# A change to a kernel

A Trainium2 kernel in raw Bass. Each change is traced through the code before it is run; then its result is given, and at the end why.

## The inputs

From the reference program:

~~~python
kernel_name = 'mk_prb_d4_jaxref_r8_78a222'
~~~

The reference program's inputs, by name, type and shape:

~~~text
L0_attn_x: float32 [2, 1024, 128]
L0_attn_Wq: float32 [128, 128]
L0_attn_bq: float32 [128]
L0_attn_Wdown: float32 [128, 32]
L0_attn_bdown: float32 [32]
L0_attn_Wup: float32 [32, 256]
L0_attn_bup: float32 [256]
L0_attn_Wout: float32 [128, 128]
L0_attn_bout: float32 [128]
L0_ffn_Ws: float32 [128, 8]
L0_ffn_bs: float32 [8]
L0_ffn_Wg: float32 [8, 128, 344]
L0_ffn_Wu: float32 [8, 128, 344]
L0_ffn_Wd: float32 [8, 344, 128]
L1_attn_W_in: float32 [128, 512]
L1_attn_conv_k: float32 [4, 128, 256]
L1_attn_conv_b: float32 [256]
L1_attn_W_x: float32 [256, 96]
L1_attn_W_dt: float32 [64, 256]
L1_attn_b_dt: float32 [256]
L1_attn_A_log: float32 [256, 16]
L1_attn_D: float32 [256]
L1_attn_W_out: float32 [256, 128]
L1_ffn_Wg: float32 [128, 16]
L1_ffn_w1: float32 [16, 128, 512]
L1_ffn_w2: float32 [16, 512, 128]
L2_attn_W_qkv: float32 [128, 384]
L2_attn_b_qkv: float32 [384]
L2_attn_W_proj: float32 [128, 128]
L2_attn_b_proj: float32 [128]
L2_ffn_gate_w: float32 [32, 128]
L2_ffn_w1: float32 [32, 128, 96]
L2_ffn_w3: float32 [32, 128, 96]
L2_ffn_w2: float32 [32, 96, 128]
L2_ffn_e_bias: float32 [32]
L3_attn_w_q: float32 [128, 1024]
L3_attn_w_k: float32 [128, 1024]
L3_attn_w_v: float32 [128, 1024]
L3_attn_w_o: float32 [1024, 128]
L3_ffn_hasher_w: float32 [32, 128]
L3_ffn_keys: float32 [32, 32]
L3_ffn_values_down: float32 [32, 128, 32]
L3_ffn_values_up: float32 [32, 32, 128]
L3_ffn_scale: float32 [1]
~~~

## The kernel

This version passes the check below. Parts that the changes do not touch are left out, as marked.

~~~python
from contextlib import ExitStack
import numpy as np
import concourse.bass as bass
from concourse import mybir
F32 = mybir.dt.float32
BF16 = mybir.dt.bfloat16
U32 = mybir.dt.uint32
ALU = mybir.AluOpType
ACT = mybir.ActivationFunctionType
AX = mybir.AxisListType
P = 128
D = 128
B = 2
T = 1024
NT = B * T
TILES = NT // P
CH = 512
# ... lines 18 to 22 left out
    def __init__(self, sem, base=0):
        self.sem, self.base, self.n = sem, base, 0
# ... lines 25 to 30 left out
class Tensors:
    pass
# ... lines 33 to 39 left out
    s.sb = lambda name, shape, dt=F32: s.ctx.enter_context(nc.sbuf_tensor(name + tag, shape, dt))
    def sem(name):
        handle = s.ctx.enter_context(nc.semaphore(name + tag))
        if g is not None:
            g.used.append(handle)
        return handle
    s.sem = sem
    s.used = []
    return s
def clear_semaphores(nc, semaphores):
    numbers = sorted(sem.num for sem in semaphores)
    with nc.Block() as block:
        @block.gpsimd
        def _(pool):
            while numbers:
                first = last = numbers.pop(0)
                while numbers and numbers[0] <= last + 1:
                    last = numbers.pop(0)
# ... lines 58 to 61 left out
        loaded = s.sem("setup_loaded")
# ... lines 63 to 74 left out
def residual_norm(nc, g, first, last):
    s = open_scope(nc, g)
    ps = g.ps
    with s.ctx:
# ... lines 79 to 82 left out
        xn = g.xn
        turned = s.sem("ln_turned")
# ... lines 85 to 107 left out
        def _(dve):
# ... lines 109 to 127 left out
            done.inc(nc.vector.reciprocal(rstd[:], std[:]))
            done.wait(dve)
            for i in range(TILES):
                op = nc.vector.tensor_scalar(xn[:, i, :], g.x[:, i, :], mv[:, i, 0:1], rstd[:, i:i + 1],
                                             ALU.subtract, ALU.mult)
                if i % 4 == 3:
                    op.then_inc(normed, 1)
            for q in range(0, 4, 2):
                dve.wait_ge(xturned, q + 1)
                nc.vector.tensor_copy(g.xnT[:, q * CH:(q + 1) * CH], ps[:, 4 + q, :]).then_inc(xcopied, 1)
            dve.wait_ge(xcopied, 4)
        @block.scalar
        def _(act):
            if last:
# ... lines 142 to 144 left out
            for q in range(1, 4, 2):
                act.wait_ge(xturned, q + 1)
                nc.scalar.copy(g.xnT[:, q * CH:(q + 1) * CH], ps[:, 4 + q, :]).then_inc(xcopied, 1)
def finish(nc, g, out):
    s = open_scope(nc, g)
    with s.ctx:
        stored = s.sem("x_stored")
        block = s.ctx.enter_context(nc.Block())
        @block.sync
        def _(sp):
# ... lines 155 to 163 stand in the diff
    wup = s.sb("wup", [32, 3, P])
    wdown = s.sb("wdown", [P, 32])
    bdown = s.sb("bdown", [32, 1])
    bias = s.sb("bias", [P, 5, P])
    cos = s.sb("cos", [P, T // P, HD])
# ... lines 169 to 201 stand in the diff
    outd = s.sem("hm_out")
# ... lines 203 to 337 stand in the diff
PARTS = 2
KT = T // P
def stage_heads(sp, nc, qk, Q, K, n, landed):
    b, h0 = n // 4, (n % 4) * 4
    for dst, which, terms in ((Q, 0, SPLIT_Q), (K, 1, SPLIT_K)):
        src = qk[which].rearrange("s (h j) n -> s j h n", j=HD)
        for t, part in enumerate(terms):
            sp.dma_start(dst[HD * t:HD * (t + 1), :, :],
                         src[part][:, bass.ds(h0, 4), bass.ds(b * T, T)]).then_inc(landed, 16)
def project_qkv(nc, g, qk, Vp, Q, K, landed, W, qscale, send):
    s = open_scope(nc, g)
    ps = g.ps
    with s.ctx:
        wqk = s.sb("wqk", [P, 2, P])
        bias = s.sb("qk_bias", [P, 2])
# ... lines 353 to 357 left out
        loaded = s.sem("qk_loaded")
# ... lines 359 to 369 left out
        def _(sp):
# ... lines 371 to 374 left out
            with sp.Fori(0, NCH) as c:
                for j in range(2):
                    sp.wait_ge(lo_done, c * 2 + (j + 1))
                    dst = qk[j].rearrange("s p n -> p s n")[:, :, bass.ds(c * CH, CH)]
# ... lines 379 to 428 left out
def column_softmax_attention(nc, g, qk, Vp, Q, K, landed, W, outT, part, transfer, ahead):
    s = open_scope(nc, g)
    ps = g.ps
    AV = 6
    UN = KT * QUAD
    RING = 3
    PR = 8
    with s.ctx:
# ... lines 437 to 439 left out
        total = s.sb("total", [P, PR])
        inv = s.sb("inv", [P, 2, QUAD])
# ... lines 442 to 451 left out
        invd = s.sem("ca_inverse")
# ... lines 453 to 516 left out
            def weigh(n, jt):
                pe.wait_ge(vd, n * KT + (jt + 1 + VDL))
                if jt == 0:
                    pe.wait_ge(oc, n)
                for half in range(2):
                    a, b = max(jt * P, half * CH), (half + 1) * CH
                    if a >= b:
                        continue
                    for h in range(QUAD):
                        mm = nc.tensor.matmul(ps[32 * h:32 * h + 32, AV + half, a % CH:CH], vdiv[:, jt % 2, h, :],
                                              probs[:, (jt * QUAD + h) % PR, a:b],
                                              start=(jt == 0), stop=(jt == (3 if half == 0 else KT - 1)))
                mm.then_inc(av, 1)
# ... lines 530 to 546 left out
            def exp(n, u):
                jt = u // QUAD
                act.wait_ge(mx, n * UN + (u + 1))
                if u % QUAD == 0:
                    act.wait_ge(av, n * KT + (jt - 1 + AVL))
                bank = 2 * (u % RING)
                src = ps[:, bank:bank + 2, :].rearrange("p b n -> p (b n)")[:, jt * P:T]
                nc.scalar.activation(probs[:, u % PR, jt * P:T], src, ACT.Exp, bias=negmax[:, u % PR:u % PR + 1],
                                     accum_out=total[:, u % PR:u % PR + 1]).then_inc(ex, 1)
# ... lines 556 to 601 left out
def route(nc, g, W, combT, experts, top, kind, prefetch, meanwhile=None):
    s = open_scope(nc, g)
    ps = g.ps
    E = experts
# ... lines 606 to 611 left out
        scale = s.sb("scale", [P, 1])
# ... lines 613 to 620 left out
        total = s.sb("total", [P, TILES])
        inv = s.sb("inv", [P, TILES])
        rest = s.sb("rest", [P, TILES, E])
        parts = s.sb("parts", [P, TILES, 3, E], BF16)
        loaded = s.sem("rt_loaded")
# ... lines 626 to 632 left out
        turned = s.sem("rt_turned")
# ... lines 634 to 638 left out
        ALL = 16 * len(tiles)
# ... lines 640 to 743 left out
def gated_experts(nc, g, W, experts, hidden, top, kind, gated=True, add=False, add_xn=False, beside=None, meanwhile=None):
# ... lines 745 to 747 left out
    ps = g.ps
    GB, UB, CB, OB = 0, 2, 4, 5
# ... lines 750 to 757 left out
        loaded = [s.sem(f"ge_loaded{k}") for k in range(pieces)]
# ... lines 759 to 774 left out
        summed = s.sem("ge_out_summed")
        side = beside(nc, g, s, W) if beside else None
# ... lines 777 to 876 left out
    ps = g.ps
# ... lines 878 to 880 left out
        xs = s.sb("xs", [P, G, B * PADT])
# ... lines 882 to 884 left out
        loaded, ALL = t.loaded, 16 * len(t.weights)
# ... lines 886 to 895 left out
        zeroed, table_cleared, sent = s.sem("si_zeroed"), s.sem("si_table_cleared"), g.rows_sent
# ... lines 897 to 994 left out
    ps = g.ps
# ... lines 996 to 1007 left out
        loaded = s.sem("ss_loaded")
# ... lines 1009 to 1015 left out
        summed = s.sem("ss_summed")
        ycopied = s.sem("ss_y_copied")
        gatedd = s.sem("ss_gated")
        outd = s.sem("ss_out")
        outc = s.sem("ss_out_copied")
# ... lines 1021 to 1146 left out
        t.loaded = s.sem("si_loaded")
# ... lines 1148 to 1165 left out
    ps = g.ps
# ... lines 1167 to 1174 left out
        less = s.sb("less", [P, TILES, ES])
# ... lines 1176 to 1183 left out
        place = s.sb("place", [P, TILES, ES])
        loc = s.sb("loc", [P, TILES])
        valid = s.sb("valid", [P, TILES])
        total = s.sb("total", [P, TILES])
        row = s.sb("row", [P, 4, TILES])
        loaded = s.sem("sr_loaded")
        product = s.sem("sr_logits")
        expd = s.sem("sr_exp")
# ... lines 1192 to 1196 left out
        ALL = 16 * len(tiles)
# ... lines 1198 to 1261 left out
    ps = g.ps
    HB, OB, TB = 0, 2, 4
    with s.ctx:
        rows = s.sb("rows", [P, ES, D])
# ... lines 1266 to 1272 left out
        turned = s.sem("se_turned")
        tcopied = s.sem("se_turned_copied")
# ... lines 1275 to 1277 left out
        expd, lnd, clipd, dud = s.sem("se_exp"), s.sem("se_ln"), s.sem("se_clipped"), s.sem("se_du")
# ... lines 1279 to 1369 left out
    ps = g.ps
    PB, TB, OB = 2, 4, 6
# ... lines 1372 to 1387 left out
        total = s.sb("total3", [P, UN])
        inv = s.sb("inv3", [P, UN])
# ... lines 1390 to 1396 left out
        MOVES = 16 * STRIDE * STRIDE
# ... lines 1398 to 1401 left out
        invd = s.sem("da_inverse")
# ... lines 1403 to 1445 left out
            def project(n, b, j, bank):
                which, c = PROJ[j]
                if j == 0:
                    pe.wait_ge(wloaded, (n // B) * 16 + 16)
                if which in "qk":
                    a = b * T + c * CH
                    mm = nc.tensor.matmul(ps[:, bank, :], w[:, "qk".index(which), :], xr[:, a:a + CH], start=True, stop=True)
                else:
                    for k in range(4):
                        rows = xr[:, b * T + (4 * c + k) * P:b * T + (4 * c + k + 1) * P]
                        mm = nc.tensor.matmul(ps[:, bank, k * P:(k + 1) * P], rows, w[:, 2, :], start=True, stop=True)
                mm.then_inc(projected, 1)
# ... lines 1458 to 1475 left out
            def turn(n, b, qt, h):
                u = 2 * qt + h
                pe.wait_ge(divd, n * UN + (u + 1))
                at_least(pe, ev_dve, n * UN + u)
                at_least(pe, ev_act, n * UN + u)
                for k in range(width(qt) // P):
                    bank, at = (TB, 0) if k == 0 else (TB + 1, k - 1)
                    mm = nc.tensor.transpose(ps[:, bank, at * P:(at + 1) * P], probs[qt % 2][h][:, k * P:(k + 1) * P], g.ident[:])
                mm.then_inc(tr, 1)
# ... lines 1485 to 1543 left out
            def exp(n, b, qt, h):
                u = 2 * qt + h
                m = width(qt)
                act.wait_ge(mxd, n * UN + (u + 1))
                at_least(act, tr, n * UN + (u - 3))
                nc.scalar.activation(probs[qt % 2][h][:, 0:m], masked[h][:, 0:m], ACT.Exp, bias=negmax[:, u:u + 1],
                                     accum_out=total[:, u:u + 1]).then_inc(ex, 1)
            def copy_turned(n, b, qt, h):
                act.wait_ge(tr, n * UN + (2 * qt + h + 1))
                at_least(act, av, n * KT + (qt - 1))
                c0, c1 = halves(qt)[0], halves(qt)[-1] + 1
                src = ps[:, TB + 1, 0:(c1 - c0) * P].rearrange("p (c r m) -> p c r m", r=STRIDE, m=RES)
                nc.scalar.copy(farT[h][:, c0:c1, :, qt, :], src).then_inc(ev_act, 1)
            def copy_out(n, b, half):
                act.wait_ge(av, n * KT + 4 * (half + 1))
                dst = outT[:, bass.ds(n // B, 1), b * T + half * CH:b * T + (half + 1) * CH].rearrange("p a n -> p (a n)")
                nc.scalar.copy(dst, ps[:, OB + half, :]).then_inc(oc, 1)
# ... lines 1561 to 1620 left out
            def copy_turned(n, b, qt, h):
                dve.wait_ge(tr, n * UN + (2 * qt + h + 1))
                at_least(dve, av, n * KT + (qt - 1))
                nc.vector.tensor_copy(ownT[qt % 2][h][:], ps[:, TB, 0:P]).then_inc(ev_dve, 1)
# ... lines 1625 to 1661 left out
def route_to_slots(nc, g, A, W, r, experts, top, kind, blocks, dispatch, prefetch, clear):
    s = open_scope(nc, g)
    ps = g.ps
    E, K = experts, top
    FILL = 1024
    MOST = NT // P
# ... lines 1668 to 1686 left out
        total = s.sb("total", [P, TILES])
# ... lines 1688 to 1690 left out
        place = s.sb("place", [P, TILES, E])
        rows = s.sb("rows", [P, K, TILES])
        steps = s.sb("steps", [P, MOST])
# ... lines 1694 to 1696 left out
        base = s.sb("base", [P, E])
        one = s.sb("one", [P, E])
        number = s.sb("number", [P, 1])
        before = s.sb("before", [P, E])
        owner = s.sb("owner", [P, 1])
        loaded = s.sem("rs_loaded")
# ... lines 1703 to 1710 left out
        turned = s.sem("rs_owner_turned")
# ... lines 1712 to 1825 left out
def block_experts(nc, g, r, w, wd, hidden, experts, blocks, dispatch, results):
    s = open_scope(nc, g)
    ps = g.ps
    XT, GU, AT, YB = 0, 1, 3, 4
    QUADS, SLOTS = blocks // 4, 4
    with s.ctx:
# ... lines 1832 to 1835 left out
        aT = s.sb("aT", [hidden, 4 * P])
        yo = s.sb("yo", [P, 2, 4, D])
        xl = [s.sem(f"be_rows_loaded{e}") for e in range(SLOTS)]
        turned = s.sem("be_rows_turned")
        tcopied = s.sem("be_rows_turned_copied")
# ... lines 1841 to 1846 left out
        ycopied = s.sem("be_out_copied")
# ... lines 1848 to 1851 left out
        rows = lambda table, n: table[n * 4 * P:(n + 1) * 4 * P, :].rearrange("(k p) d -> p k d", p=P)
# ... lines 1853 to 1915 left out
        def _(act):
            def copy_out(n):
                act.wait_ge(down, n + 1)
                if n >= 2:
                    act.wait_ge(ystored[n % 2], 16 * (n // 2))
                nc.scalar.copy(yo[:, n % 2].rearrange("p k d -> p (k d)"), ps[:, YB, :]).then_inc(ycopied, 1)
            for n in range(QUADS):
# ... lines 1923 to 1926 left out
                if n:
                    copy_out(n - 1)
            copy_out(QUADS - 1)
        @block.vector
        def _(dve):
            def copy_rows(n):
                dve.wait_ge(turned, n + 1)
                if n:
                    dve.wait_ge(up, n)
                nc.vector.tensor_copy(xT[:], ps[:, XT, :]).then_inc(tcopied, 1)
            copy_rows(0)
            for n in range(QUADS):
# ... lines 1939 to 1941 left out
                nc.vector.tensor_tensor(four(a), four(act_g), gu[:, :, :, hidden:2 * hidden], ALU.mult).then_inc(ad, 1)
# ... lines 1943 to 1947 left out
                nc.vector.tensor_copy(aT[:], ps[0:hidden, AT, :]).then_inc(acopied, 1)
def mix_and_experts(nc, g, r, W, w, wd, wloaded, hidden, experts, blocks, dispatch, results, sent, got, back):
    s = open_scope(nc, g)
    ps = g.ps
    GB, UB, XT, AT, YB = 0, 1, 2, 3, 4
    FT = -(-hidden // P)
    WIDE = FT * P
    size = lambda j: min(P, hidden - j * P)
    QUADS, SLOTS = blocks // 4, 4
# ... lines 1957 to 1965 stand in the diff
        a = s.sb("a", [P, 2, WIDE])
        aT = s.sb("aT", [P, 2, WIDE])
        yo = s.sb("yo", [P, 2, 4, D])
        xl = [s.sem(f"me_rows_loaded{e}") for e in range(SLOTS)]
        acleared = s.sem("me_hidden_cleared")
        turned = s.sem("me_rows_turned")
        tcopied = s.sem("me_rows_turned_copied")
# ... lines 1973 to 1978 left out
        ycopied = s.sem("me_out_copied")
        ystored = [s.sem(f"me_out_stored{e}") for e in range(2)]
# ... lines 1981 to 1992 stand in the diff
            for q in range(SLOTS):
                sp.dma_start(xb[:, q], rows(dispatch, q)).then_inc(xl[q], 16)
            for q in range(QUADS):
                if q + SLOTS < QUADS:
                    sp.wait_ge(turned, q + 1)
                    sp.dma_start(xb[:, q % SLOTS], rows(dispatch, q + SLOTS)).then_inc(xl[q % SLOTS], 16)
                sp.wait_ge(ycopied, q + 1)
                sp.dma_start(rows(results, q), yo[:, q % 2]).then_inc(ystored[q % 2], 16)
# ... lines 2001 to 2003 left out
        def _(pool):
            nc.gpsimd.memset(a[:, :, hidden:WIDE], 0.0).then_inc(acleared, 1)
            def fetch(first, last):
                for e in range(2):
                    pool.wait_ge(ystored[e], 16 * QUADS // 2)
                for n in range(first, last):
                    k, i = n // TILES, n % TILES
                    turn, half = n // GROUP // 2, n // GROUP % 2
                    if n % GROUP == 0 and turn:
# ... lines 2013 to 2032 stand in the diff
            def load_owners(q):
                owners[q] = nc.values_load_multi_w_load_instructions(r.owner[0:1, 4 * q:4 * q + 4], engines=[mybir.EngineType.PE],
                                                                     min_val=0, max_val=experts - 1)[1]
            def turn_rows(q):
                pe.wait_ge(xl[q % SLOTS], 16 * (q // SLOTS + 1))
                if q:
                    pe.wait_ge(tcopied, q)
                for k in range(4):
                    mm = nc.tensor.transpose(ps[:, XT, k * P:(k + 1) * P], xb[:, q % SLOTS, k], g.ident[:])
                mm.then_inc(turned, 1)
            def up_proj(n):
                q, k = n // 4, n % 4
                pe.wait_ge(tcopied, q + 1)
# ... lines 2046 to 2049 left out
                nc.tensor.matmul(ps[:, GB, 0:hidden], rowsT, w[:, 0, bass.ds(e * hidden, hidden)], start=True, stop=True).then_inc(up, 1)
                nc.tensor.matmul(ps[:, UB, 0:hidden], rowsT, w[:, 1, bass.ds(e * hidden, hidden)], start=True, stop=True).then_inc(up, 1)
            def turn_hidden(n):
# ... lines 2053 to 2055 left out
                for j in range(FT):
                    mm = nc.tensor.transpose(ps[:, AT, j * P:(j + 1) * P], a[:, n % 2, j * P:(j + 1) * P], g.ident[:])
                mm.then_inc(aturned, 1)
# ... lines 2059 to 2069 stand in the diff
            def work(n):
                q, k = n // 4, n % 4
                if n == 0:
                    pe.wait_ge(acleared, 1)
                    load_owners(0)
                    turn_rows(0)
                    up_proj(0)
                turn_hidden(n)
                if n + 1 < blocks:
                    up_proj(n + 1)
                down_proj(n)
# ... lines 2081 to 2092 stand in the diff
                act.wait_ge(up, 2 * n + 1)
                if n >= 2:
                    act.wait_ge(ad, n - 1)
                nc.scalar.activation(act_g[:, n % 2, :], ps[:, GB, 0:hidden], ACT.Silu).then_inc(silud, 1)
            def work(n):
                q, k = n // 4, n % 4
                if n == 0:
                    silu(0)
                act.wait_ge(aturned, n + 1)
                if n >= 2:
                    act.wait_ge(down, n - 1)
                nc.scalar.copy(aT[:, n % 2, :], ps[:, AT, 0:WIDE]).then_inc(acopied, 1)
                if n + 1 < blocks:
                    silu(n + 1)
                if k == 3:
# ... lines 2108 to 2120 stand in the diff
                dve.wait_ge(up, 2 * n + 2)
                dve.wait_ge(silud, n + 1)
                if n == 0:
# ... lines 2124 to 2126 left out
                nc.vector.tensor_tensor(a[:, n % 2, 0:hidden], act_g[:, n % 2, :], ps[:, UB, 0:hidden], ALU.mult).then_inc(ad, 1)
            def copy_rows(q):
                dve.wait_ge(turned, q + 1)
                if q >= 2:
                    dve.wait_ge(up, 2 * 4 * (q - 1))
                nc.vector.tensor_copy(xT[:, q % 2, :], ps[:, XT, :]).then_inc(tcopied, 1)
            def work(n):
                q, k = n // 4, n % 4
                if n == 0:
                    copy_rows(0)
                    multiply(0)
                if n + 1 < blocks:
# ... lines 2139 to 2150 stand in the diff
                for i in range(TILES):
                    if k:
                        dve.wait_ge(added, (k - 1) * TILES + i + 1)
# ... lines 2154 to 2160 stand in the diff
        added = s.sem("pc_added")
        block = s.ctx.enter_context(nc.Block())
        @block.tensor
# ... lines 2164 to 2169 left out
        def _(dve):
            for half in range(2):
                dve.wait_ge(got[half], 16 * top * TILES // 2)
            for k in range(top):
                for i in range(TILES):
                    if k:
                        dve.wait_ge(added, (k - 1) * TILES + i + 1)
                    nc.vector.scalar_tensor_tensor(g.x[:, i, :], back[:, k * TILES + i, :], r.weight[:, k, i:i + 1], g.x[:, i, :],
                                                   ALU.mult, ALU.add).then_inc(added, 1)
            dve.wait_ge(added, top * TILES)
def output_projection(nc, g, s, W, outT, terms, by_residue=False):
    OPB, OPN = 1, 3
    ps = g.ps
    wo = s.sb("op_weights", [P, terms, P])
    bo = s.sb("op_bias", [P, 1]) if "bout" in W else None
    loaded = s.sem("op_loaded")
    product = s.sem("op_product")
    stored = s.sem("op_stored")
    ALL = 32 if bo else 16
    def sync(sp):
        sp.dma_start(wo[:], W["wout"]).then_inc(loaded, 16)
        if bo:
            sp.dma_start(bo[:], W["bout"]).then_inc(loaded, 16)
    def tensor(pe):
        pe.wait_ge(loaded, ALL)
        for c in range(NCH):
            if c >= OPN:
                pe.wait_ge(stored, c - OPN + 1)
            for q in range(terms):
                mm = nc.tensor.matmul(ps[:, OPB + c % OPN, :], wo[:, q, :], outT[:, q, c * CH:(c + 1) * CH],
                                      start=(q == 0), stop=(q == terms - 1))
            mm.then_inc(product, 1)
    def scalar(act):
        act.wait_ge(loaded, ALL)
        for c in range(NCH):
            act.wait_ge(product, c + 1)
            dst, src = g.branchT[:, c * CH:(c + 1) * CH], ps[:, OPB + c % OPN, :]
            if by_residue:
                dst = dst.rearrange("p (t m r) -> p t r m", r=STRIDE, m=RES)
                src = src.rearrange("p (t r m) -> p t r m", r=STRIDE, m=RES)
            if bo:
                nc.scalar.activation(dst, src, ACT.Identity, bias=bo[:]).then_inc(stored, 1)
            else:
                nc.scalar.copy(dst, src).then_inc(stored, 1)
        act.wait_ge(stored, NCH)
    steps = Tensors()
    steps.sync, steps.tensor, steps.scalar = sync, tensor, scalar
    return steps
def program(nc, A, out, scratch, layers=(0, 1, 2, 3)):
    g = open_scope(nc)
    with g.ctx:
        g.x = g.sb("x", [P, TILES, D])
        g.xn = g.sb("xn", [P, TILES, D])
        g.xnT = g.sb("xnT", [P, NT])
        g.branchT = g.sb("branchT", [P, NT])
        g.ident = g.sb("ident", [P, P])
        g.identb = g.sb("identb", [P, P], BF16)
        g.ps = g.ctx.enter_context(nc.psum_tensor("ps", [P, 8, CH], F32))
# ... lines 2228 to 2231 left out
        dispatch0 = nc.dram_tensor("dispatch0", (BLOCKS0 * P, D), F32, kind="Internal").ap()
        results0 = nc.dram_tensor("results0", (BLOCKS0 * P, D), F32, kind="Internal").ap()
        g.rows2_sent = [g.sem(f"rows2_sent{e}") for e in range(2)]
        g.rows2_back = [g.sem(f"rows2_back{e}") for e in range(2)]
        dispatch2 = nc.dram_tensor("dispatch2", (BLOCKS2 * P, D), F32, kind="Internal").ap()
        results2 = nc.dram_tensor("results2", (BLOCKS2 * P, D), F32, kind="Internal").ap()
# ... lines 2238 to 2249 left out
def layer0(nc, g, A, scratch):
    W = weights(A, 0)
    EXPERTS, TOP, HIDDEN = 8, 2, 344
    FT = -(-HIDDEN // P)
    dispatch, results = scratch["dispatch0"], scratch["results0"]
# ... lines 2255 to 2257 left out
        r.slot = s.sb("slot", [P, TOP, TILES], U32)
# ... lines 2259 to 2283 left out
def layer2(nc, g, A, scratch):
    W = weights(A, 2)
    EXPERTS, TOP, HIDDEN = 32, 4, 96
    dispatch, results = scratch["dispatch2"], scratch["results2"]
    s = open_scope(nc, g)
    r = Tensors()
    with s.ctx:
        r.slot = s.sb("slot", [P, TOP, TILES], U32)
# ... lines 2292 to 2294 left out
        sent, got = g.rows2_sent, g.rows2_back
        GROUP = 8
        MOVES = TOP * TILES
# ... lines 2298 to 2315 left out
        with ss.ctx:
            Vp = ss.sb("Vp", [P, TILES, P])
            Q = [ss.sb(f"Q{i}", [P, QUAD, T], BF16) for i in range(2)]
            K = [ss.sb(f"K{i}", [P, QUAD, T], BF16) for i in range(2)]
# ... lines 2320 to 2345 left out
            def fetch(pool, step):
                for n in range(2 * step, 2 * step + 2) if step is not None else []:
                    k, i = n // TILES, n % TILES
                    turn, half = n // GROUP // 2, n // GROUP % 2
                    if n % GROUP == 0 and turn:
                        pool.wait_ge(got[half], 16 * GROUP * turn)
                    nc.gpsimd.indirect_dma_start(back[:, n, :], None, results,
                                                 bass.IndirectOffsetOnAxis(ap=r.slot[:, k, i:i + 1], axis=0)).then_inc(got[half], 16)
# ... lines 2354 to 2356 left out
    W = weights(A, 3)
# ... lines 2358 to 2362 left out
        gated_experts(nc, g, W, experts=32, hidden=32, top=4, kind="keys", gated=False, add=True, add_xn=True,
                      meanwhile=projection)
# ... lines 2365 to 2375 left out
    inv = (1.0 / 10000.0 ** (np.arange(0, 8, 2, dtype=f) / f(8))).astype(f)
    freqs = np.arange(T, dtype=f)[:, None] * inv[None, :]
    rows = lambda a: a.astype(f).reshape(T // P, P, 8).transpose(1, 0, 2)
# ... lines 2379 to 2387 left out
    half = lambda v: v.reshape(G, P).T
# ... lines 2389 to 2461 left out
    scratch = {"qk": nc.dram_tensor("qk_parts", (2, 3, P, NT), BF16, kind="Internal").ap(),
               "dispatch": nc.dram_tensor("dispatch", (DUMP + NT, D), F32, kind="Internal").ap(),
               "expert_out": nc.dram_tensor("expert_out", (DUMP, D), F32, kind="Internal").ap()}
# ... lines 2465 to 2473 left out
~~~

## The check

Each version is built for the chip and then run in the instruction-level simulator with its race detector on. The run must end, and the outputs must be finite and agree with the reference within bounds. A version can fail by a data race, a semaphore race, a deadlock, NaN or inf, wrong values, a read of memory that it has not written, or a refusal by the build. The simulator fills memory that was never written with NaN and refuses most reads of bytes that still belong to an earlier tile.

## Change 1, to the kernel above

~~~diff
--- before.py
+++ after.py
@@ -155,9 +155,9 @@
             sp.dma_start(out.rearrange("(i p) d -> p i d", p=P), g.x[:]).then_inc(stored, 16)
             sp.wait_ge(stored, 16)
 HEADS, HD = 16, 8
-PAIR_STEPS = 11
-def head_mixing(nc, g, s, W):
-    QB, KB = 6, 7
+LATE = 10
+def head_mixing(nc, g, s, W, late):
+    QB, KB, OB = 6, 7, 5
     ps = g.ps
     scale = float(HD) ** -0.5
     wq = s.sb("wq", [P, 2, P])
@@ -169,33 +169,38 @@
     sin = s.sb("sin", [P, T // P, HD])
     wout = s.sb("wout", [P, P])
     bout = s.sb("bout", [P, 1])
-    xs = s.sb("xs", [P, 2, P])
     lat = s.sb("lat", [32, 2, P])
-    proj = s.sb("proj", [P, 2, 5, P])
+    proj = s.sb("proj", [P, 3, 5, P])
     rc = s.sb("rc", [P, 2, 2, P])
     rs = s.sb("rs", [P, 2, 2, P])
     qk = s.sb("qk", [P, 2, 2, P])
-    prod = s.sb("prod", [P, 2, HEADS, HEADS, HD])
-    att = s.sb("att", [P, 2, HEADS, HEADS])
-    top = s.sb("top", [P, 2, HEADS])
+    prod = s.sb("prod", [P, HEADS, HEADS, HD])
+    weighed = s.sb("weighed", [P, 2, HEADS, HEADS * HD])
+    att = s.sb("att", [P, HEADS, HEADS])
+    top = s.sb("top", [P, HEADS])
     less = s.sb("less", [P, 2, HEADS, HEADS])
     prob = s.sb("prob", [P, 2, HEADS, HEADS])
-    total = s.sb("total", [P, 2, HEADS])
-    inv = s.sb("inv", [P, 2, HEADS])
-    mixed = s.sb("mixed", [P, 2, HEADS, HD])
+    total = s.sb("total", [P, HEADS])
+    inv = s.sb("inv", [P, HEADS])
+    mixed = s.sb("mixed", [P, HEADS, HD])
     norm = s.sb("norm", [P, 2, P])
     oT = s.sb("oT", [P, 2, P])
     loaded = s.sem("hm_loaded")
-    staged = s.sem("hm_x_staged")
     latd = s.sem("hm_latent")
     latc = s.sem("hm_latent_copied")
     projd = s.sem("hm_projected")
     biased = s.sem("hm_biased")
+    turnedrc = s.sem("hm_rotated_parts")
     roped = s.sem("hm_roped")
-    multp = s.sem("hm_scores_product")
-    vec = s.sem("hm_vector_steps")
+    multd = s.sem("hm_scores_product")
+    attd = s.sem("hm_scores")
+    topd = s.sem("hm_top")
+    totald = s.sem("hm_total")
+    invd = s.sem("hm_inverse")
+    lessd = s.sem("hm_less")
     expd = s.sem("hm_exp")
     wmp = s.sem("hm_weigh_product")
+    summed = s.sem("hm_weighed_summed")
     normd = s.sem("hm_normal")
     turned = s.sem("hm_turned")
     tcopied = s.sem("hm_turned_copied")
@@ -203,135 +208,124 @@
     outc = s.sem("hm_out_copied")
     tiles = dict(wq=wq, wup=wup, wdown=wdown, bdown=bdown, bias=bias, cos=cos, sin=sin, wout=wout, bout=bout)
     ALL = 16 * len(tiles)
-    VS = 14
     def sync(sp):
         for n, t in tiles.items():
             sp.dma_start(t[:], W[n]).then_inc(loaded, 16)
         sp.wait_ge(loaded, ALL)
-    def scalar(act, i, step, late):
-        if (step, late) in ((0, False), (1, False)):
-            e = step
-            act.wait_ge(projd, i * 2 + e)
-            nc.scalar.copy(xs[:, e, :], g.xnT[:, bass.ds((i * 2 + e) * P, P)]).then_inc(staged, 1)
-        if (step, late) in ((0, True), (2, False)):
-            e = step // 2
-            act.wait_ge(latd, i * 2 + e + 1)
-            nc.scalar.activation(lat[:, e, :], ps[0:32, KB, 384:512], ACT.Identity, bias=bdown[:]).then_inc(latc, 1)
-        if (step, late) in ((4, True), (6, True)):
-            e = (step - 4) // 2
-            act.wait_ge(vec, i * VS + 4 * (e + 1))
-            act.wait_ge(wmp, i * 2)
-            nc.scalar.activation(prob[:, e], less[:, e], ACT.Exp, scale=scale).then_inc(expd, 1)
-        if (step, late) in ((9, False), (10, False)):
-            e = step - 9
-            act.wait_ge(turned, i * 2 + e + 1)
-            nc.scalar.copy(oT[:, e, :], ps[:, KB, 0:P]).then_inc(tcopied, 1)
-        if (step, late) in ((9, True), (10, True)):
-            e = step - 9
-            act.wait_ge(outd, i * 2 + e + 1)
-            nc.scalar.activation(g.branchT[:, bass.ds((i * 2 + e) * P, P)], ps[:, QB, 384:512], ACT.Identity,
-                                 bias=bout[:]).then_inc(outc, 1)
-    def tensor(pe, i, step, late):
-        if (step, late) in ((0, False), (1, True)):
-            e = step
-            pe.wait_ge(staged, i * 2 + e + 1)
-            pe.wait_ge(biased, i * 2 + e)
-            if e == 0:
-                pe.wait_ge(outc, i * 2)
-            nc.tensor.matmul(ps[0:32, KB, 384:512], wdown[:], xs[:, e, :], start=True, stop=True).then_inc(latd, 1)
-            nc.tensor.matmul(ps[:, QB, 0:256], xs[:, e, :], wq[:].rearrange("p a n -> p (a n)"), start=True, stop=True)
-        if (step, late) in ((0, True), (2, True)):
-            e = step // 2
-            pe.wait_ge(latc, i * 2 + e + 1)
-            nc.tensor.matmul(ps[:, KB, 0:384], lat[:, e, :], wup[:].rearrange("p a n -> p (a n)"),
-                             start=True, stop=True).then_inc(projd, 1)
-        if (step, late) in ((9, False), (10, False)):
-            e = step - 9
-            pe.wait_ge(normd, i * 2 + e + 1)
-            nc.tensor.transpose(ps[:, KB, 0:P], norm[:, e, :], g.ident[:]).then_inc(turned, 1)
-        if (step, late) in ((9, True), (10, True)):
-            e = step - 9
-            pe.wait_ge(tcopied, i * 2 + e + 1)
-            pe.wait_ge(outc, i * 2 + e)
-            nc.tensor.matmul(ps[:, QB, 384:512], wout[:], oT[:, e, :], start=True, stop=True).then_inc(outd, 1)
-    def scores_product(e):
-        q = qk[:, e, 0, :].rearrange("p (h d) -> p h d", d=HD)[:, :, None, :].to_broadcast([P, HEADS, HEADS, HD])
-        k = qk[:, e, 1, :].rearrange("p (g d) -> p g d", d=HD)[:, None, :, :].to_broadcast([P, HEADS, HEADS, HD])
-        return nc.vector.tensor_tensor(prod[:, e], q, k, ALU.mult)
-    def weigh_product(e):
-        a = prob[:, e, :, None, :].to_broadcast([P, HEADS, HD, HEADS])
-        v = proj[:, e, 4, :].rearrange("p (g d) -> p d g", d=HD)[:, None, :, :].to_broadcast([P, HEADS, HD, HEADS])
-        dst = prod[:, e].rearrange("p h g d -> p h (g d)").rearrange("p h (d g) -> p h d g", g=HEADS)
-        return nc.gpsimd.tensor_tensor(dst, a, v, ALU.mult)
-    def rotate(pool, i):
-        if i == 0:
+    def heads(a):
+        return a.rearrange("p (h d) -> p h d", d=HD)
+    def latent(pe, t):
+        if t:
+            pe.wait_ge(biased, t)
+        rows = g.xnT[:, t * P:(t + 1) * P]
+        nc.tensor.matmul(ps[0:32, KB, 384:512], wdown[:], rows, start=True, stop=True).then_inc(latd, 1)
+        nc.tensor.matmul(ps[:, QB, 0:256], rows, wq[:].rearrange("p a n -> p (a n)"), start=True, stop=True)
+    def project(pe, t):
+        pe.wait_ge(latc, t + 1)
+        nc.tensor.matmul(ps[:, KB, 0:384], lat[:, t % 2, :], wup[:].rearrange("p a n -> p (a n)"),
+                         start=True, stop=True).then_inc(projd, 1)
+    def turn(pe, t):
+        pe.wait_ge(normd, t + 1)
+        if t:
+            pe.wait_ge(outc, t)
+        nc.tensor.transpose(ps[:, OB, 0:P], norm[:, t % 2, :], g.ident[:]).then_inc(turned, 1)
+    def out(pe, t):
+        pe.wait_ge(tcopied, t + 1)
+        nc.tensor.matmul(ps[:, OB, P:2 * P], wout[:], oT[:, t % 2, :], start=True, stop=True).then_inc(outd, 1)
+    def copy_latent(act, t):
+        act.wait_ge(latd, t + 1)
+        nc.scalar.activation(lat[:, t % 2, :], ps[0:32, KB, 384:512], ACT.Identity, bias=bdown[:]).then_inc(latc, 1)
+    def exp(act, t):
+        act.wait_ge(lessd, t + 1)
+        if t >= 2:
+            act.wait_ge(wmp, t - 1)
+        nc.scalar.activation(prob[:, t % 2], less[:, t % 2], ACT.Exp, scale=scale).then_inc(expd, 1)
+    def copy_turned(act, t):
+        act.wait_ge(turned, t + 1)
+        nc.scalar.copy(oT[:, t % 2, :], ps[:, OB, 0:P]).then_inc(tcopied, 1)
+    def copy_out(act, t):
+        act.wait_ge(outd, t + 1)
+        nc.scalar.activation(g.branchT[:, t * P:(t + 1) * P], ps[:, OB, P:2 * P], ACT.Identity, bias=bout[:]).then_inc(outc, 1)
+    def rotate(engine, ops, t):
+        engine.wait_ge(biased, t + 1)
+        if t >= 2:
+            engine.wait_ge(multd, t - 1)
+        where = t % (T // P)
+        c = cos[:, where:where + 1, :].to_broadcast([P, HEADS, HD])
+        sn = sin[:, where:where + 1, :].to_broadcast([P, HEADS, HD])
+        for j in range(2):
+            ops.tensor_tensor(heads(rc[:, t % 2, j, :]), heads(proj[:, t % 3, 2 * j, :]), c, ALU.mult)
+            last = ops.tensor_tensor(heads(rs[:, t % 2, j, :]), heads(proj[:, t % 3, 2 * j + 1, :]), sn, ALU.mult)
+        last.then_inc(turnedrc, 1)
+        engine.wait_ge(turnedrc, t + 1)
+        ops.tensor_tensor(qk[:, t % 2], rc[:, t % 2], rs[:, t % 2], ALU.add).then_inc(roped, 1)
+    def rotate_pool(pool, t):
+        if t == 0:
             pool.wait_ge(loaded, ALL)
-        for e in range(2):
-            n = (i * 2 + e) * 2
-            pool.wait_ge(biased, i * 2 + e + 1)
-            where = (i * 2 + e) % (T // P)
-            c = cos[:, where:where + 1, :].to_broadcast([P, HEADS, HD])
-            sn = sin[:, where:where + 1, :].to_broadcast([P, HEADS, HD])
-            v = lambda t: t.rearrange("p (h d) -> p h d", d=HD)
-            for j in range(2):
-                nc.gpsimd.tensor_tensor(v(rc[:, e, j, :]), v(proj[:, e, 2 * j, :]), c, ALU.mult)
-                last = nc.gpsimd.tensor_tensor(v(rs[:, e, j, :]), v(proj[:, e, 2 * j + 1, :]), sn, ALU.mult)
-            last.then_inc(roped, 1)
-            pool.wait_ge(roped, n + 1)
-            if i:
-                pool.wait_ge(multp, i * 2 + e - 1)
-            nc.gpsimd.tensor_tensor(qk[:, e], rc[:, e], rs[:, e], ALU.add).then_inc(roped, 1)
-    def weigh(pool, i):
-        for e in range(2):
-            pool.wait_ge(expd, i * 2 + e + 1)
-            weigh_product(e).then_inc(wmp, 1)
-    def add_bias(dve, i, e):
-        dve.wait_ge(projd, i * 2 + e + 1)
-        dve.wait_ge(wmp, i * 2)
-        nc.vector.tensor_tensor(proj[:, e, 0:2, :], ps[:, QB, 0:256].rearrange("p (a n) -> p a n", a=2), bias[:, 0:2, :], ALU.add)
-        nc.vector.tensor_tensor(proj[:, e, 2:5, :], ps[:, KB, 0:384].rearrange("p (a n) -> p a n", a=3), bias[:, 2:5, :],
+        if t < late:
+            rotate(pool, nc.gpsimd, t)
+    def weigh(pool, t):
+        pool.wait_ge(expd, t + 1)
+        if t >= 2:
+            pool.wait_ge(summed, t - 1)
+        a = prob[:, t % 2, :, None, :].to_broadcast([P, HEADS, HD, HEADS])
+        v = proj[:, t % 3, 4, :].rearrange("p (g d) -> p d g", d=HD)[:, None, :, :].to_broadcast([P, HEADS, HD, HEADS])
+        nc.gpsimd.tensor_tensor(weighed[:, t % 2].rearrange("p h (d g) -> p h d g", g=HEADS), a, v, ALU.mult).then_inc(wmp, 1)
+    def add_bias(dve, t):
+        dve.wait_ge(projd, t + 1)
+        if t >= 3:
+            dve.wait_ge(wmp, t - 2)
+        nc.vector.tensor_tensor(proj[:, t % 3, 0:2, :], ps[:, QB, 0:256].rearrange("p (a n) -> p a n", a=2), bias[:, 0:2, :], ALU.add)
+        nc.vector.tensor_tensor(proj[:, t % 3, 2:5, :], ps[:, KB, 0:384].rearrange("p (a n) -> p a n", a=3), bias[:, 2:5, :],
                                 ALU.add).then_inc(biased, 1)
-    def vector(dve, i, step, late):
-        base = i * VS
-        for e in range(2):
-            n = base + 4 * e
-            if (step, late) == (2 * e, True):
-                add_bias(dve, i, e)
-            if (step, late) == (3 + 2 * e, False):
-                dve.wait_ge(roped, (i * 2 + e + 1) * 2)
-                dve.wait_ge(vec, base)
-                scores_product(e).then_inc(multp, 1)
-            if (step, late) == (3 + 2 * e, True):
-                dve.wait_ge(multp, i * 2 + e + 1)
-                nc.vector.tensor_reduce(att[:, e].rearrange("p h g -> p (h g)"), prod[:, e].rearrange("p h g d -> p (h g) d"),
-                                        AX.X, ALU.add).then_inc(vec, 1)
-            if (step, late) == (4 + 2 * e, False):
-                dve.wait_ge(vec, n + 1)
-                nc.vector.tensor_reduce(top[:, e], att[:, e], AX.X, ALU.max).then_inc(vec, 1)
-                dve.wait_ge(vec, n + 2)
-                nc.vector.tensor_tensor(less[:, e], att[:, e], top[:, e, :, None].to_broadcast([P, HEADS, HEADS]),
-                                        ALU.subtract).then_inc(vec, 2)
-        for e in range(2):
-            n = base + 8 + 3 * e
-            if (step, late) == (6 + 2 * e, True):
-                dve.wait_ge(expd, i * 2 + e + 1)
-                nc.vector.tensor_reduce(total[:, e], prob[:, e], AX.X, ALU.add).then_inc(vec, 1)
-            if (step, late) == (7 + 2 * e, True):
-                dve.wait_ge(vec, n + 1)
-                nc.vector.reciprocal(inv[:, e], total[:, e]).then_inc(vec, 1)
-                dve.wait_ge(wmp, i * 2 + e + 1)
-                nc.vector.tensor_reduce(mixed[:, e].rearrange("p h d -> p (h d)"),
-                                        prod[:, e].rearrange("p h g d -> p h (g d)").rearrange("p h (d g) -> p (h d) g", g=HEADS),
-                                        AX.X, ALU.add).then_inc(vec, 1)
-            if (step, late) == (8 + 2 * e, False):
-                dve.wait_ge(vec, n + 3)
-                dve.wait_ge(turned, i * 2)
-                nc.vector.tensor_tensor(norm[:, e, :].rearrange("p (h d) -> p h d", d=HD), mixed[:, e],
-                                        inv[:, e, :, None].to_broadcast([P, HEADS, HD]), ALU.mult).then_inc(normd, 1)
-    steps = Tensors()
-    steps.sync, steps.tensor, steps.scalar, steps.vector, steps.rotate, steps.weigh = sync, tensor, scalar, vector, rotate, weigh
-    steps.loaded, steps.all_loaded, steps.out_copied = loaded, ALL, outc
-    return steps
+        if t >= late:
+            rotate(dve, nc.vector, t)
+    def scores(dve, t):
+        dve.wait_ge(roped, t + 1)
+        if t:
+            dve.wait_ge(attd, t)
+        q = heads(qk[:, t % 2, 0, :])[:, :, None, :].to_broadcast([P, HEADS, HEADS, HD])
+        k = heads(qk[:, t % 2, 1, :])[:, None, :, :].to_broadcast([P, HEADS, HEADS, HD])
+        nc.vector.tensor_tensor(prod[:], q, k, ALU.mult).then_inc(multd, 1)
+    def sum_scores(dve, t):
+        dve.wait_ge(multd, t + 1)
+        if t:
+            dve.wait_ge(lessd, t)
+        nc.vector.tensor_reduce(att[:].rearrange("p h g -> p (h g)"), prod[:].rearrange("p h g d -> p (h g) d"),
+                                AX.X, ALU.add).then_inc(attd, 1)
+    def subtract_top(dve, t):
+        dve.wait_ge(attd, t + 1)
+        nc.vector.tensor_reduce(top[:], att[:], AX.X, ALU.max).then_inc(topd, 1)
+        dve.wait_ge(topd, t + 1)
+        if t >= 2:
+            dve.wait_ge(expd, t - 1)
+        nc.vector.tensor_tensor(less[:, t % 2], att[:], top[:, :, None].to_broadcast([P, HEADS, HEADS]),
+                                ALU.subtract).then_inc(lessd, 1)
+    def sum_weighed(dve, t):
+        dve.wait_ge(expd, t + 1)
+        nc.vector.tensor_reduce(total[:], prob[:, t % 2], AX.X, ALU.add).then_inc(totald, 1)
+        dve.wait_ge(totald, t + 1)
+        if t:
+            dve.wait_ge(normd, t)
+        nc.vector.reciprocal(inv[:], total[:]).then_inc(invd, 1)
+        dve.wait_ge(wmp, t + 1)
+        nc.vector.tensor_reduce(mixed[:].rearrange("p h d -> p (h d)"),
+                                weighed[:, t % 2].rearrange("p h (d g) -> p (h d) g", g=HEADS), AX.X, ALU.add).then_inc(summed, 1)
+    def normalise(dve, t):
+        dve.wait_ge(summed, t + 1)
+        dve.wait_ge(invd, t + 1)
+        if t >= 2:
+            dve.wait_ge(turned, t - 1)
+        nc.vector.tensor_tensor(heads(norm[:, t % 2, :]), mixed[:], inv[:, :, None].to_broadcast([P, HEADS, HD]),
+                                ALU.mult).then_inc(normd, 1)
+    m = Tensors()
+    m.sync, m.loaded, m.all_loaded, m.out_copied = sync, loaded, ALL, outc
+    m.latent, m.project, m.turn, m.out = latent, project, turn, out
+    m.copy_latent, m.exp, m.copy_turned, m.copy_out = copy_latent, exp, copy_turned, copy_out
+    m.rotate, m.weigh = rotate_pool, weigh
+    m.add_bias, m.scores, m.sum_scores, m.subtract_top, m.sum_weighed, m.normalise = (
+        add_bias, scores, sum_scores, subtract_top, sum_weighed, normalise)
+    return m
 STACK = HD * len(SPLIT_Q)
 QUAD = 4
 STEPS = B * HEADS // QUAD
@@ -1957,9 +1951,9 @@
     TOP = 2
     MOVES = TOP * TILES
     GROUP = 8
-    BEGIN, END = 6, 72
+    PLACES, BEGIN = 5, 1
     with s.ctx:
-        side = head_mixing(nc, g, s, W)
+        mix = head_mixing(nc, g, s, W, LATE)
         xb = s.sb("xb", [P, SLOTS, 4, D])
         xT = s.sb("xT", [P, 2, 4 * P])
         act_g = s.sb("act_g", [P, 2, hidden])
@@ -1981,12 +1975,11 @@
         added = s.sem("me_added")
         block = s.ctx.enter_context(nc.Block())
         rows = lambda table, n: table[n * 4 * P:(n + 1) * 4 * P, :].rearrange("(k p) d -> p k d", p=P)
-        at_step = [[] for _ in range(8 * PAIR_STEPS)]
-        for n in range(blocks):
-            at_step[BEGIN + n * (END - BEGIN) // blocks].append(n)
+        blocks_at = lambda t, place: [n for n in [(t - BEGIN) * PLACES + place] if t >= BEGIN and n < blocks]
+        last_with_blocks = BEGIN + -(-blocks // PLACES)
         @block.sync
         def _(sp):
-            side.sync(sp)
+            mix.sync(sp)
             sp.wait_ge(wloaded[0], 16 * wloaded[1])
             for half in range(2):
                 sp.wait_ge(sent[half], 16 * MOVES // 2)
@@ -2013,20 +2006,23 @@
                         pool.wait_ge(got[half], 16 * GROUP * turn)
                     nc.gpsimd.indirect_dma_start(back[:, n, :], None, results,
                                                  bass.IndirectOffsetOnAxis(ap=r.slot[:, k, i:i + 1], axis=0)).then_inc(got[half], 16)
-            for i in range(TILES // 2):
-                side.rotate(pool, i)
-                if i == 0:
-                    for n in range(MOVES):
-                        tile, k = n // TOP, n % TOP
-                        turn, half = n // GROUP // 2, n // GROUP % 2
-                        if n % GROUP == 0 and turn:
-                            pool.wait_ge(sent[half], 16 * GROUP * turn)
-                        nc.gpsimd.indirect_dma_start(dispatch, bass.IndirectOffsetOnAxis(ap=r.slot[:, k, tile:tile + 1], axis=0),
-                                                     g.xn[:, tile, :], None).then_inc(sent[half], 16)
-                if i == TILES // 2 - 1:
-                    fetch(0, MOVES // 2)
-                side.weigh(pool, i)
-            fetch(MOVES // 2, MOVES)
+            mix.rotate(pool, 0)
+            for n in range(MOVES):
+                tile, k = n // TOP, n % TOP
+                turn, half = n // GROUP // 2, n // GROUP % 2
+                if n % GROUP == 0 and turn:
+                    pool.wait_ge(sent[half], 16 * GROUP * turn)
+                nc.gpsimd.indirect_dma_start(dispatch, bass.IndirectOffsetOnAxis(ap=r.slot[:, k, tile:tile + 1], axis=0),
+                                             g.xn[:, tile, :], None).then_inc(sent[half], 16)
+            fetched = 0
+            for t in range(TILES):
+                if t + 1 < TILES:
+                    mix.rotate(pool, t + 1)
+                mix.weigh(pool, t)
+                if t > last_with_blocks:
+                    until = MOVES if t == TILES - 1 else MOVES * (t - last_with_blocks) // (TILES - 1 - last_with_blocks)
+                    fetch(fetched, until)
+                    fetched = until
         @block.tensor
         def _(pe):
             owners = {}
@@ -2059,11 +2055,11 @@
             def down_proj(n):
                 q, k = n // 4, n % 4
                 pe.wait_ge(acopied, n + 1)
-                if k == 0 and q >= 2:
-                    pe.wait_ge(ycopied, q - 1)
+                if k == 0 and q:
+                    pe.wait_ge(ycopied, q)
                 e = owners[q][k]
                 for j in range(FT):
-                    mm = nc.tensor.matmul(ps[:, YB + q % 2, k * P:(k + 1) * P], aT[0:size(j), n % 2, j * P:(j + 1) * P],
+                    mm = nc.tensor.matmul(ps[:, YB, k * P:(k + 1) * P], aT[0:size(j), n % 2, j * P:(j + 1) * P],
                                           wd[0:size(j), j, bass.ds(e, 1), :].rearrange("h a d -> h (a d)"),
                                           start=(j == 0), stop=(j == FT - 1))
                 mm.then_inc(down, 1)
@@ -2081,12 +2077,24 @@
                 if k == 1 and q + 1 < QUADS:
                     load_owners(q + 1)
                     turn_rows(q + 1)
-            pe.wait_ge(side.loaded, side.all_loaded)
-            for t in range(8 * PAIR_STEPS):
-                side.tensor(pe, t // PAIR_STEPS, t % PAIR_STEPS, False)
-                for n in at_step[t]:
+            pe.wait_ge(mix.loaded, mix.all_loaded)
+            for t in range(2):
+                mix.latent(pe, t)
+                mix.project(pe, t)
+            for t in range(TILES + 2):
+                if 2 <= t:
+                    mix.turn(pe, t - 2)
+                if t + 2 < TILES:
+                    mix.latent(pe, t + 2)
+                for n in blocks_at(t, 0):
                     work(n)
-                side.tensor(pe, t // PAIR_STEPS, t % PAIR_STEPS, True)
+                if t + 2 < TILES:
+                    mix.project(pe, t + 2)
+                if 2 <= t:
+                    mix.out(pe, t - 2)
+                for place in range(1, PLACES):
+                    for n in blocks_at(t, place):
+                        work(n)
         @block.scalar
         def _(act):
             def silu(n):
@@ -2108,13 +2116,26 @@
                     act.wait_ge(down, n + 1)
                     if q >= 2:
                         act.wait_ge(ystored[q % 2], 16 * (q // 2))
-                    nc.scalar.copy(yo[:, q % 2].rearrange("p k d -> p (k d)"), ps[:, YB + q % 2, :]).then_inc(ycopied, 1)
-            act.wait_ge(side.loaded, side.all_loaded)
-            for t in range(8 * PAIR_STEPS):
-                side.scalar(act, t // PAIR_STEPS, t % PAIR_STEPS, False)
-                for n in at_step[t]:
+                    nc.scalar.copy(yo[:, q % 2].rearrange("p k d -> p (k d)"), ps[:, YB, :]).then_inc(ycopied, 1)
+            act.wait_ge(mix.loaded, mix.all_loaded)
+            for t in range(2):
+                mix.copy_latent(act, t)
+            for t in range(TILES + 2):
+                if 2 <= t:
+                    mix.copy_turned(act, t - 2)
+                if t + 2 < TILES:
+                    mix.copy_latent(act, t + 2)
+                for n in blocks_at(t, 0):
                     work(n)
-                side.scalar(act, t // PAIR_STEPS, t % PAIR_STEPS, True)
+                if 2 <= t:
+                    mix.copy_out(act, t - 2)
+                for place in range(1, 4):
+                    for n in blocks_at(t, place):
+                        work(n)
+                if t < TILES:
+                    mix.exp(act, t)
+                for n in blocks_at(t, 4):
+                    work(n)
         @block.vector
         def _(dve):
             def multiply(n):
@@ -2139,12 +2160,31 @@
                     multiply(n + 1)
                 if k == 1 and q + 1 < QUADS:
                     copy_rows(q + 1)
-            dve.wait_ge(side.loaded, side.all_loaded)
-            for t in range(8 * PAIR_STEPS):
-                side.vector(dve, t // PAIR_STEPS, t % PAIR_STEPS, False)
-                for n in at_step[t]:
+            dve.wait_ge(mix.loaded, mix.all_loaded)
+            mix.add_bias(dve, 0)
+            for t in range(TILES + 1):
+                if t + 1 < TILES:
+                    mix.add_bias(dve, t + 1)
+                for n in blocks_at(t, 0):
                     work(n)
-                side.vector(dve, t // PAIR_STEPS, t % PAIR_STEPS, True)
+                if t < TILES:
+                    mix.scores(dve, t)
+                for n in blocks_at(t, 1):
+                    work(n)
+                if t < TILES:
+                    mix.sum_scores(dve, t)
+                for n in blocks_at(t, 2):
+                    work(n)
+                if t < TILES:
+                    mix.subtract_top(dve, t)
+                for n in blocks_at(t, 3):
+                    work(n)
+                if t:
+                    mix.sum_weighed(dve, t - 1)
+                for n in blocks_at(t, 4):
+                    work(n)
+                if t:
+                    mix.normalise(dve, t - 1)
             for half in range(2):
                 dve.wait_ge(got[half], 16 * MOVES // 2)
             for k in range(TOP):
@@ -2154,7 +2194,7 @@
                     nc.vector.scalar_tensor_tensor(g.x[:, i, :], back[:, k * TILES + i, :], r.weight[:, k, i:i + 1], g.x[:, i, :],
                                                    ALU.mult, ALU.add).then_inc(added, 1)
             dve.wait_ge(added, TOP * TILES)
-            dve.wait_ge(side.out_copied, TILES)
+            dve.wait_ge(mix.out_copied, TILES)
 def project_and_combine(nc, g, r, back, projection, got, top):
     s = open_scope(nc, g)
     with s.ctx:
~~~

### Trace

1. The diff, in order.
- Header of `head_mixing`: `PAIR_STEPS` becomes `LATE = 10`, and the new `OB = 5` is a PSUM bank.
- Tiles: `xs` goes, `proj` gets 3 slots, `prod` gets one, `weighed` is new with 2, and `att`, `top`, `total`, `inv`, `mixed` drop to one.
- Semaphores: `staged`, `vec` go; `turnedrc`, `attd`, `topd`, `totald`, `invd`, `lessd`, `summed` come; `multp` becomes `multd`.
- Step functions: rewritten per tile `t`. `rotate` runs on Pool for t < 10 and on Vector from t = 10.
- `mix_and_experts`: `blocks_at` with 5 places per tile; Pool, PE, ACT and DVE loops re-laid; `YB + q % 2` becomes `YB` (bank 4 only).

2. Space. Per partition `prod` gives back 8192 bytes, `weighed` takes 16384, `proj` takes 2560 more, `xs` and `att` give back 1024 each, and `mixed`, `top`, `total`, `inv` give back 704. Growth is about 7.8 KiB. The total cannot be formed because other tiles are left out. Semaphores rise by five in this scope.

3. Bank 4. Does `down_proj` of quad q overwrite bank 4 while ACT copies quad q-1? `if k == 0 and q: pe.wait_ge(ycopied, q)` waits for copies 0..q-1. ACT's copy of quad 0 follows block 3 and needs `down` at 4, and PE's block 4 waits after that. Closed, with no cycle.

4. Bank 5. `turn(t)` writes columns 0:128 after `outc >= t`, so the previous tile's reads of both column ranges have ended. `out(t)` waits `tcopied >= t+1`, which puts it after ACT's read. ACT's `copy_out` waits `outd`. Each pair of engines on the bank is ordered.

5. Banks 6 and 7. `latent(t)` waits `biased >= t`, so DVE's reads for t-1 are finished. `project(t)` waits `latc >= t+1`, so ACT has read columns 384:512. DVE's second add carries `biased` and the first has no increment of its own; the Trainium skill's VectorE page calls that queue strict FIFO, with an output hazard that holds the next op until the pipe empties. The read of bank 6 is therefore before the increment.

6. Reused SBUF slots. `proj[t % 3]` is rewritten after `wmp >= t-2`, meaning weigh(t-3). `prob[t % 2]` is rewritten after `wmp >= t-1`, and DVE's earlier sum has passed its `totald` wait before `lessd` t+1 exists. `less` waits `expd`, `weighed` waits `summed`, `norm` waits `turned`, `prod` waits `attd`, `att` and `top` wait `lessd`, and `inv` and `mixed` wait `normd`. `oT[t % 2]` is safe through `turn`'s `outc` wait. These hold.

7. Progress on the first trips. PE issues latent 0 and project 0, then latent 1 waits `biased >= 1`, which DVE gives in `add_bias(0)`. At t = 1, blocks 0..4 run; DVE's `normalise(0)` ends step 1 and PE's `turn(0)` opens step 2. ACT's `exp(1)` follows block 3, and DVE's `subtract_top(1)` is before its own block 3, so no cycle appears. The last PE trip, t = 17, does turn(15) and out(15), for which `normalise(15)` comes at DVE t = 16.

8. The engine change at t = 10. Who increments `turnedrc`? `last.then_inc(turnedrc, 1)` on Pool for tiles 0..9 (values 1..10 in the intended order) and on Vector for tiles 10..15. The waits are `engine.wait_ge(turnedrc, t + 1)`. `roped` has the same two writers. Does anything order Vector's first increment after Pool's tile-9 increments?

9. Vector's path to rotate(10). It is called in `add_bias(dve, 10)` at the top of DVE trip t = 9, before `scores(9)`. What DVE has waited for by then: `roped >= 9` in scores(8), so Pool's tiles 0..8; `wmp >= 8` in sum_weighed(7) during trip 8 and again in `add_bias(10)`; `biased >= 11`, which is its own; and `multd >= 9`, its own scores(8). Nothing there names tile 9.

10. Pool's path to rotate(9). Pool trip t issues `rotate(t + 1)` then `weigh(t)`. Rotate(9) is in trip 8, after weigh(7) and before weigh(8). `wmp >= 8` shows weigh(7) only, so it places DVE just before rotate(9), not behind it. Pool's rotate(9) itself needs `biased >= 10`, from `add_bias(9)` in DVE trip 8, and `multd >= 8`. Both rotations can therefore be in flight together, Pool on slot 1 of `rc`/`rs` and Vector on slot 0.

11. The numbers. With `turnedrc` at 9, Pool issues four products for tile 9 and stands at `wait_ge(turnedrc, 10)`. Vector issues four products for tile 10 and its last one may raise the count to 10 first. Pool's wait is then met by Vector's increment while Pool's own products may be unfinished. The skill's GPSIMD page describes Pool completion as something only a semaphore waiter sees, and that wait is what this line was for; `rc[:, 1]` and `rs[:, 1]` could be read early.

12. The same on `roped`. Vector waits `turnedrc >= 11`, which needs both rotations' products but not Pool's add into `qk[:, 1]`. After both products, Pool's add 9 and Vector's add 10 are unordered. `scores(9)` waits `roped >= 10`: the count is 9 after tile 8, and either increment makes it 10. If it is Vector's, `qk[:, 1]` may still hold tile 7's values. Does a later line close it, such as `attd >= 9` in scores(9)? That is DVE's own tensor_reduce and says nothing of Pool. The suspicion stands.

13. Later tiles. From tile 11 on, only Vector increments. By then `scores(10)` has waited `roped >= 11`, which counts both adds, so the ambiguity is confined to the handover at tiles 9 and 10.

14. Remaining places. Pool's `fetch` starts after `last_with_blocks` and waits `ystored`, whose stores depend on blocks already issued on the other engines; no cycle with `weigh` is seen. The operands are elementwise SBUF ops on Pool, none touching PSUM. `copy_out` writes `g.branchT` and DVE ends on `out_copied >= 16`.

15. Weighing. Buffers and banks are guarded and the loops appear to run out. The handover of `rotate` leaves `turnedrc >= 10` and `roped >= 10` each reachable by two unordered increments on different engines. This is in the ordering itself, so it would be found whatever the timing. A data race on `rc`, `rs` or `qk` is the consequence and ranks second. The forecast is a semaphore race.

Verdict before the run: it fails with a semaphore race (chance of passing: 8 in 100).

### Result

The version failed with a semaphore race.

~~~text
SemaphoreRace: DVE (I-3914) increments semaphore 137:hm_rotated_parts_5 from 10 to 11 and is not ordered after Pool (I-636)'s wait for it >= 10, which can be met by Pool (I-634) (incremented it to 10) and also by this update: on hardware the wait may pass after either.
~~~

## Trying a fix

Steps 8 to 11 found it: DVE (I-3914) is tile 10's last product, Pool (I-634) tile 9's, and Pool (I-636) the wait `turnedrc >= 10`. Waiting for `roped >= 10` before Vector's first rotation orders it behind Pool's add, closing step 12's handover on `roped` too.

~~~diff
--- before.py
+++ after.py
@@ -279,4 +279,6 @@
         nc.vector.tensor_tensor(proj[:, t % 3, 2:5, :], ps[:, KB, 0:384].rearrange("p (a n) -> p a n", a=3), bias[:, 2:5, :],
                                 ALU.add).then_inc(biased, 1)
+        if t == late:
+            dve.wait_ge(roped, late)
         if t >= late:
             rotate(dve, nc.vector, t)
~~~

Pool's wait for `turnedrc >= 10` precedes its add 9, which raises `roped` to 10, which Vector now awaits before touching either semaphore. Pool's rotate(9) needs `biased >= 10` and `multd >= 8`, both issued in DVE trip 8 or earlier, and follows weigh(7), so no cycle is added. No memory or semaphore is added. What remains is a second fault hidden behind this one, in the re-laid loops or left-out lines. Chance of passing: 88 in 100.

The patched version passed the check.

The pass confirms that this wait orders the handover of both counters, `turnedrc` and `roped`, in the simulator; the patched version was not run on a chip. It cures the fault and keeps the split at `LATE`. It gives up one overlap: rotate(10) on Vector no longer runs beside rotate(9) on Pool. `scores(9)` needed Pool's add 9 in any case.

## Why change 1 failed

The rule behind the message is that a wait for at least a count is in error when an update that it did not count could also meet it, and that update is ordered neither after the wait nor after the increments that the wait counted. Vector's increment at tile 10 was ordered after neither. Before the change only Pool raised `roped`, so no second engine could meet its waits.

On a chip, by the code, `scores(9)` could read tile 7's values in `qk[:, 1]`. Whether Pool's own early add would go wrong is unsettled, since its cores work on their own partitions.

The trace in hindsight. The forecast of a semaphore race was right, and by the true cause.

Step 13 is false in "By then `scores(10)` has waited `roped >= 11`". rotate(11) sits in `add_bias(11)` at the top of Vector's trip 10, before `scores(10)`; the last such wait in the failing version was `roped >= 10` in `scores(9)`. What points past Pool's tile 9 there is `wmp >= 9`, from weigh(8), queued behind rotate(9).

Step 5 is false in "VectorE page calls that queue strict FIFO": the TensorE and PSUM pages say that, and the VectorE page adds that an op not held starts earlier.

The `roped` doubt of step 12 is not named by the message, but it follows from the code. The patched version closes it with the same wait, and with it the data race that step 15 ranks second.

To carry over. When a change lets a second engine run a step that raises a running-count semaphore, check at the handover, for each wait on an earlier count and on whichever engine it stands, whether the new engine's first increment is ordered behind that wait or behind the increments that it counts. If it is behind neither, either engine's increment can meet that wait.
